# A change to a kernel

A Trainium2 kernel in raw Bass. Each change is traced through the code before it is run; then its result is given, and at the end why.

## The inputs

From the reference program:

~~~python
kernel_name = 'mk_lm_tower_d2_tok_ids256_r4_5f1791'
~~~

The reference program's inputs, by name, type and shape:

~~~text
x: int32 [128, 128]
fside_BS_outcomes: float32 [128, 128]
fside_BS_timestamps: float32 [128, 128]
L0_tok_h_q: float32 [25000, 64]
L0_tok_W_o: float32 [1]
L0_tok_W_dt: float32 [1]
L0_tok_W_proj_w: float32 [64, 66]
L0_tok_W_proj_b: float32 [64]
L0_tok_ln_g: float32 [64]
L0_tok_ln_b: float32 [64]
L0_attn_E: float32 [64, 256]
L0_attn_Dx: float32 [256, 64]
L0_attn_Dy: float32 [256, 64]
L0_ffn_gamma: float32 [64]
L0_ffn_beta: float32 [64]
L0_ffn_Wr: float32 [64, 8]
L0_ffn_br: float32 [8]
L0_ffn_W1: float32 [8, 64, 128]
L0_ffn_b1: float32 [8, 128]
L0_ffn_W2: float32 [8, 128, 64]
L0_ffn_b2: float32 [8, 64]
L1_attn_Wq: float32 [64, 64]
L1_attn_bq: float32 [64]
L1_attn_Wk: float32 [64, 64]
L1_attn_bk: float32 [64]
L1_attn_Wv: float32 [64, 64]
L1_attn_bv: float32 [64]
L1_attn_Wo: float32 [64, 64]
L1_attn_bo: float32 [64]
L1_ffn_Wg: float32 [64, 8]
L1_ffn_bg: float32 [8]
L1_ffn_W1: float32 [8, 64, 256]
L1_ffn_b1: float32 [8, 256]
L1_ffn_W2: float32 [8, 256, 64]
L1_ffn_b2: float32 [8, 64]
~~~

## The kernel

This version passes the check below. Parts that the changes do not touch are left out, as marked.

~~~python
from contextlib import ExitStack
import concourse.bass as bass
from concourse import mybir
ALU = mybir.AluOpType
ACT = mybir.ActivationFunctionType
AX = mybir.AxisListType
F32 = mybir.dt.float32
F32R = mybir.dt.float32r
I32 = mybir.dt.int32
U32 = mybir.dt.uint32
P = 128
G = 4
D = 64
N = 256
NCH = N // P
NE = 8
GT = G * P
# ... lines 18 to 23 left out
        self.eng, self.sem, self.n = eng, sem, 0
# ... lines 25 to 34 left out
def tower(nc, a, out):
# ... lines 36 to 41 left out
    with ctx:
        def sb(name, shape, dt=F32):
            return ctx.enter_context(nc.sbuf_tensor(name, shape, dt))
        def ps(name, shape):
            return ctx.enter_context(nc.psum_tensor(name, shape, F32))
        def sem(name):
            return ctx.enter_context(nc.semaphore(name))
# ... lines 49 to 59 left out
        w.et = sb("et", [P, NCH, D])
        w.decay = sb("decay", [P, P])
        w.sel_in = sb("sel_in", [P, G, G])
# ... lines 63 to 89 left out
def _setup(nc, a, w, B, NQ, stage):
    def sb(name, shape, dt=F32):
        return stage.enter_context(nc.sbuf_tensor(name, shape, dt))
    def sem(name):
        return stage.enter_context(nc.semaphore(name))
# ... lines 95 to 99 left out
    dx2 = sb("st_dx2", [P, NCH, 2 * D])
    dy2 = sb("st_dy2", [P, NCH, 2 * D])
# ... lines 102 to 152 left out
    for half in range(2):
        rows = slice(half * D, half * D + D)
        loads += [
            (w1a[rows, :].rearrange("d (e h) -> d e h", e=NE), a["L0_ffn_W1"].rearrange("e d h -> d e h")),
            (w1b[rows, :].rearrange("d (e h) -> d e h", e=NE), a["L1_ffn_W1"].rearrange("e d h -> d e h")),
            (w.f0_b2[rows, :], a["L0_ffn_b2"].rearrange("(p two) d -> two d p", two=2)[half]),
            (w.f1_b2[rows, :], a["L1_ffn_b2"].rearrange("(p two) d -> two d p", two=2)[half]),
# ... lines 160 to 166 left out
    with nc.Block() as block:
# ... lines 168 to 173 left out
        def _(pool):
            own = Order(pool, g_order)
            nc.gpsimd.memset(w.ident[:], 1.0).then_inc(g_order, own.one())
            nc.gpsimd.memset(w.sel_in[:], 1.0).then_inc(g_order, own.one())
# ... lines 178 to 188 left out
            nc.gpsimd.affine_select(out=w.sel_in[:], in_=w.sel_in[:], compare_op=ALU.is_equal, fill=0.0,
# ... lines 190 to 199 left out
        def _(pe):
# ... lines 201 to 206 left out
            for c in range(NCH):
# ... lines 208 to 232 left out
        def _(dve):
# ... lines 234 to 238 left out
            nc.vector.tensor_scalar(w.f0_wr[:], wr0[:], gamma[:, 0:1], None, ALU.mult).then_inc(order, own.one())
# ... lines 240 to 250 left out
            nc.vector.tensor_copy(w.et[:], bank[2][:, 0:P].rearrange("p (c d) -> p c d", c=NCH)).then_inc(order, own.one())
# ... lines 252 to 259 left out
            nc.vector.tensor_tensor(w.f0_b1[:, :, 0], bank[4][:, 0:NE], w.f0_b1[:, :, 0], ALU.add).then_inc(order, own.one())
            nc.vector.tensor_tensor(w.f0_br[:], bank[4][:, NE:2 * NE], w.f0_br[:], ALU.add).then_inc(order, own.one())
            nc.vector.tensor_scalar(w1a[:], w1a[:], gamma[:, 0:1], None, ALU.mult).then_inc(order, own.one())
# ... lines 263 to 271 left out
            nc.vector.tensor_scalar(w.feat_all[:, :, 0], w.feat_all[:, :, 0], w_feat[:, 0:1], None,
                                    ALU.mult).then_inc(order, own.one())
            nc.vector.tensor_scalar(w.feat_all[:, :, 1], w.feat_all[:, :, 1], w_feat[:, 1:2], None,
                                    ALU.mult).then_inc(order, own.one())
# ... lines 276 to 293 left out
            yield from iteration(pair * 2 + u, u)
    for it in range(NG, NG + lanes - 1):
        yield from iteration(it, it % 2)
def some(count):
    return not (isinstance(count, int) and count <= 0)
def held(eng, value):
    return value if isinstance(value, int) else eng.snap(value)
def parity_count(g, q, each):
    return each * (g // 2 + 1) if isinstance(g, int) else g * (each // 2) + (each - q * (each // 2))
def wide(ap, n):
    return ap.unsqueeze(2).to_broadcast([ap.shape[0], ap.shape[1], n])
# ... lines 305 to 311 stand in the diff
def _layer0(nc, a, w, NG, stage, out):
    def sb(name, shape, dt=F32):
        return stage.enter_context(nc.sbuf_tensor(name, shape, dt))
    def ps(name, shape):
        return stage.enter_context(nc.psum_tensor(name, shape, F32))
    def sem(name):
        return stage.enter_context(nc.semaphore(name))
    xin = [sb(f"xin{q}", [P, G, D + 4]) for q in range(2)]
    idx_g = sb("idx_g", [P, 2, G], I32)
    xt = sb("xt", [D + 3, GT])
    st = {k: sb(f"st{k}", [P, G, 2]) for k in range(1, 6)}
# ... lines 323 to 325 left out
    nb = {k: sb(f"nb{k}", [P, G]) for k in range(1, 6)}
    z = {k: sb(f"z{k}", [P, G, D]) for k in range(1, 6)}
    vn = {k: sb(f"vn{k}", [P, G]) for k in (2, 5)}
    rn = {k: sb(f"rn{k}", [P, G]) for k in (2, 5)}
    rr5 = sb("rr5", [P, G])
    zg = sb("zg", [P, G, D])
    h0 = sb("h0", [P, G, D])
    h1 = sb("h1", [P, G, D])
    lnv = sb("lnv", [P, G, D])
    split = {k: sb(f"split{k}", [P, G, 2 * D], F32R) for k in (2, 3, 5)}
    et_in = sb("et_in", [P, GT], F32R)
# ... lines 337 to 348 stand in the diff
    ix, ixf = sb("ix", [P, G, NE], U32), sb("ixf", [P, G, 2])
    gap, th, wt2 = sb("gap", [P, G]), sb("th", [P, G]), sb("wt2", [P, G, 2])
    eq = sb("eq", [P, 2, G, NE])
    gate = sb("gate", [P, G, NE])
    gt = sb("gt", [G * NE, P])
    wb = [sb(f"wb{q}", [P, NE // 2, GT]) for q in range(2)]
    hid = sb("hid", [P, 2, 2, GT])
    part = sb("part", [P, 2, GT])
    acc = sb("acc", [P, GT])
    p_t, p_tm, p_gr = ps("p_t", [P, 512]), ps("p_tm", [P, 2 * G, D]), ps("p_gr", [P, 512])
    p_u, p_h, p_y = ps("p_u", [P, NCH, GT]), ps("p_h", [P, 2, GT]), ps("p_y", [P, GT])
    gathered = [sem(f"gathered{q}") for q in range(2)]
    idx_ready, feat_ready = sem("idx_ready"), sem("feat_ready")
    t1_ready, xt_ready, proj_ready = sem("t1_ready"), sem("xt_ready"), sem("proj_ready")
    stats = {k: sem(f"stats{k}") for k in range(1, 6)}
    rstd = {k: sem(f"rstd{k}") for k in range(1, 6)}
    bias = {k: sem(f"bias{k}") for k in range(1, 6)}
    z_ready = {k: sem(f"z_ready{k}") for k in range(1, 6)}
    vn_ready = {k: sem(f"vn_ready{k}") for k in (2, 5)}
    rn_ready = {k: sem(f"rn_ready{k}") for k in (2, 5)}
    h0_ready, lnv_ready = sem("h0_ready"), sem("lnv_ready")
# ... lines 370 to 376 stand in the diff
    logit_psum, gap_ready, th_ready = sem("logit_psum"), sem("gap_ready"), sem("th_ready")
    gate_ready, gt_psum, gt_stored = sem("gate_ready"), sem("gt_psum"), sem("gt_stored")
    wb_loaded = [sem(f"wb_loaded{q}") for q in range(2)]
    up_psum, hid_ready, down_psum = sem("up_psum"), sem("hid_ready"), sem("down_psum")
    part_ready, acc_ready, tf_ready, h2_ready = sem("part_ready"), sem("acc_ready"), sem("tf_ready"), sem("h2_ready")
    d_own, a_own, p_own, t_own, s_own = sem("d_own"), sem("a_own"), sem("p_own"), sem("t_own"), sem("s_own")
    ones_ready = sem("ones_ready")
    stored = sem("stored")
    NPAIR = NE // 2
    def ahead(g, n):
        return min(g + n, NG) if isinstance(g, int) else g + n
    def seqs(g):
        return w.h_all[:, bass.ds(g * G, G), :]
    with nc.Block() as block:
        @block.gpsimd
        def _(pool):
# ... lines 393 to 396 left out
            def power(k, src):
                nc.gpsimd.tensor_tensor(ve[k][:], src, w.eps[:], ALU.add).then_inc(p_own, own.one())
                pool.wait_ge(p_own, own.n)
            for step, g, q in turns(pool, TF + 1, NG, own):
                if step == GATHER:
                    if some(g - 1):
# ... lines 403 to 417 left out
                if step == Z1:
                    pool.wait_ge(z_ready[1], g + 1)
                    nc.gpsimd.tensor_tensor(zg[:], z[1][:], rows(w.lng[:], G), ALU.mult).then_inc(p_own, own.one())
                    pool.wait_ge(p_own, own.n)
                    nc.gpsimd.tensor_tensor(h0[:], zg[:], rows(w.lnb[:], G), ALU.add).then_inc(h0_ready, 1)
                if step in (E2, V5):
                    k = {E2: 2, V5: 5}[step]
                    pool.wait_ge(vn_ready[k], g + 1)
                    power(k, vn[k][:])
                    nc.gpsimd.tensor_tensor(rn[k][:], ve[k][:], w.mhalf[:], ALU.pow).then_inc(rn_ready[k], 1)
                if step == T2:
# ... lines 429 to 437 stand in the diff
                        pool.wait_ge(part_ready, g * NPAIR + (p + 1))
                        ins = nc.gpsimd.tensor_tensor(acc[:], acc[:], part[:, p % 2, :], ALU.add)
                        ins.then_inc(acc_ready, 1)
                        if p < NPAIR - 1:
                            if some(g * (NPAIR - 1) + p):
                                pool.wait_ge(acc_ready, g * (NPAIR - 1) + p)
        @block.tensor
        def _(pe):
            own = Order(pe, t_own)
            def transposes(src, width):
                for j in range(G):
# ... lines 449 to 453 left out
            def down(g, p):
                pe.wait_ge(hid_ready, g * NE + (2 * p + 2))
                if some(g * NPAIR + p):
                    pe.wait_ge(part_ready, g * NPAIR + p)
                for half in range(2):
                    last = nc.tensor.matmul(p_y[half * D:half * D + D, :], w.f0_w2[:, 2 * p + half, 0, :],
                                            hid[:, p % 2, half, :], start=True, stop=True)
                last.then_inc(down_psum, 1)
            pe.wait_ge(ones_ready, 1)
            for step, g, q in turns(pe, TF + 1, NG, own):
# ... lines 464 to 473 left out
                if step in (T2, T3, T4):
                    k = {T2: 2, T3: 3, T4: 5}[step]
                    pe.wait_ge(split_ready[k], g + 1)
                    if step == T3:
                        pe.wait_ge(xt_ready, ahead(g, T3 // K + 1))
                    if step == T4:
                        pe.wait_ge(in_ready[3], ahead(g, 2))
                    transposes(lambda j: split[k][:, j, :].bitcast(F32), P).then_inc(t_ready[k], 1)
                if step == U:
                    pe.wait_ge(in_ready[2], g + 1)
                    for c in range(NCH):
                        cols = slice(c * P, (c + 1) * P)
# ... lines 486 to 495 stand in the diff
                    for j in range(G):
                        last = nc.tensor.matmul(p_gr[:, j * P:(j + 1) * P], w.sel_out[:, j, :], r_c[:],
                                                start=True, stop=True)
                    last.then_inc(r_psum, 1)
                if step == GRAM:
                    pe.wait_ge(x_ready, g + 1)
# ... lines 502 to 508 stand in the diff
                    pe.wait_ge(pm_ready, g + 1)
                    pe.wait_ge(lnv_ready, g + 1)
                    for j in range(G):
                        last = nc.tensor.matmul(p_gr[:, j * D:(j + 1) * D], pm[:, j * P:(j + 1) * P], lnv[:, j, :],
                                                start=True, stop=True)
                    last.then_inc(a_ready, 1)
                if step == Y:
                    pe.wait_ge(in_ready[3], g + 1)
                    pe.wait_ge(r_ready, ahead(g, 2))
                    for c in range(NCH):
                        cols = slice(c * P, (c + 1) * P)
                        last = stacked(p_u[:, c, :], w.dy_hi[:, cols], w.dy_lo[:, cols], at_in[:])
                    last.then_inc(y_psum, 1)
                if step == V:
                    pe.wait_ge(y_ready, g + 1)
                    for j in range(G):
                        for c in range(NCH):
                            last = nc.tensor.matmul(p_u[:, 1, j * D:(j + 1) * D], y[:, c, j * P:(j + 1) * P], w.et[:, c, :],
                                                    start=(c == 0), stop=(c == NCH - 1))
                    last.then_inc(v_ready, 1)
                if step == GATE:
                    pe.wait_ge(in_ready[5], g + 1)
                    pe.wait_ge(y_ready, ahead(g, 2))
                    for j in range(G):
                        last = nc.tensor.matmul(p_u[:, 0, j * NE:(j + 1) * NE],
# ... lines 534 to 540 left out
                if step in (F0, F1, F2, F3, F4):
# ... lines 542 to 544 left out
                    if p < NPAIR:
                        for half in range(2):
                            cols = slice((2 * p + half) * P, (2 * p + half + 1) * P)
                            last = stacked(p_h[:, half, :], w.f0_w1_hi[:, cols], w.f0_w1_lo[:, cols], xs[q][:])
                            last.then_inc(up_psum, 1)
                if step == TF:
                    pe.wait_ge(acc_ready, g * (NPAIR - 1) + (NPAIR - 1))
# ... lines 552 to 554 left out
        def _(act):
# ... lines 556 to 561 left out
            nc.scalar.activation(th[:], w.eps[:], ACT.Gelu).then_inc(a_own, own.one())
            act.wait_ge(a_own, own.n)
            for step, g, q in turns(act, TF + 1, NG, own):
# ... lines 565 to 574 left out
                if step == Z3:
                    act.wait_ge(bias[3], g + 1)
                    normalise(3, lambda j: p_gr[:, j * D:(j + 1) * D], rs[3], nb[3])
                if step == H1:
                    act.wait_ge(bias[4], g + 1)
                    normalise(4, lambda j: p_u[:, 1, j * D:(j + 1) * D], rs[4], nb[4])
# ... lines 581 to 583 left out
                if step in (T2, T3, T4):
                    k, dst = {T2: (2, et_in), T3: (3, at_in), T4: (5, xs[q])}[step]
                    act.wait_ge(t_ready[k], g + 1)
                    nc.scalar.activation(dst[:], p_t[:], ACT.Identity).then_inc(in_ready[k], 1)
                if step == U:
                    act.wait_ge(u_psum, g + 1)
                    nc.scalar.activation(u[:], p_u[:], ACT.Relu).then_inc(u_ready, 1)
                if step == R:
                    act.wait_ge(r_psum, g + 1)
                    nc.scalar.activation(ab[:], p_gr[:], ACT.Copy, scale=DECAY).then_inc(ab_ready, 1)
# ... lines 594 to 596 left out
                if step == WT:
                    act.wait_ge(gt_psum, g + 1)
                    if some(g * 16):
                        act.wait_ge(gt_stored, g * 16)
                    nc.scalar.activation(gt[:], p_tm[0:G * NE, 0:2, :].rearrange("p a d -> p (a d)"), ACT.Identity).then_inc(a_own, own.one())
                    if some((g - 1) * NPAIR):
                        act.wait_ge(part_ready, (g - 1) * NPAIR)
                    act.wait_ge(a_own, own.n)
                    act.dma_start(w.gates[0][:, bass.ds(g * GT, GT)].rearrange("e (j t) -> j e t", j=G),
                                  gt[:]).then_inc(gt_stored, 16)
                if step in (F0, F1, F2, F3):
                    p = step - F0
                    for half in range(2):
                        e = 2 * p + half
                        act.wait_ge(up_psum, g * NE + (e + 1))
                        nc.scalar.activation(hid[:, p % 2, half, :], p_h[:, half, :], ACT.Gelu,
                                             bias=w.f0_b1[:, e, 0:1]).then_inc(hid_ready, 1)
        @block.vector
        def _(dve):
# ... lines 616 to 624 left out
            def offset(k, scale):
                nc.vector.scalar_tensor_tensor(nb[k][:], st[k][:, :, 0], -1.0, scale[:], ALU.mult,
                                               ALU.mult).then_inc(bias[k], 1)
            def normal_variance(k):
                nc.vector.tensor_tensor(vn[k][:], rs[k][:], rs[k][:], ALU.mult).then_inc(d_own, own.one())
                dve.wait_ge(d_own, own.n)
                nc.vector.tensor_tensor(vn[k][:], vn[k][:], st[k][:, :, 1], ALU.mult).then_inc(vn_ready[k], 1)
# ... lines 632 to 638 left out
            for step, g, q in turns(dve, TF + 1, NG, own):
# ... lines 640 to 645 left out
                if step == A:
                    dve.wait_ge(a_ready, g + 1)
                    moments(3, lambda j: p_gr[:, j * D:(j + 1) * D])
                if step == V:
                    dve.wait_ge(v_ready, g + 1)
                    moments(4, lambda j: p_u[:, 1, j * D:(j + 1) * D])
# ... lines 652 to 663 left out
                if step == Z5:
                    dve.wait_ge(rn_ready[5], g + 1)
                    nc.vector.tensor_tensor(rr5[:], rs[5][:], rn[5][:], ALU.mult).then_inc(d_own, own.one())
# ... lines 667 to 672 left out
                if step == S:
                    dve.wait_ge(s_ready, g + 1)
                    nc.vector.tensor_copy(s_c[:], p_u[0:G, 0, 0:P]).then_inc(d_own, own.one())
                    dve.wait_ge(d_own, own.n)
                    nc.vector.tensor_tensor_scan(m_c[:], s_c[:], s_c[:], 0.0, ALU.max, ALU.max).then_inc(d_own, own.one())
                    for _ in range(4):
                        dve.wait_ge(d_own, own.n)
                        nc.vector.tensor_scalar(sig[:, 1:P + 1], m_c[:], DECAY / TINY, None, ALU.mult).then_inc(d_own, own.one())
                        dve.wait_ge(d_own, own.n)
                        nc.vector.scalar_tensor_tensor(m_c[:], sig[:, 0:P], DECAY, s_c[:], ALU.min, ALU.add).then_inc(d_own, own.one())
                    dve.wait_ge(d_own, own.n)
                    nc.vector.tensor_scalar(m_c[:], m_c[:], TINY, None, ALU.max).then_inc(d_own, own.one())
                    dve.wait_ge(d_own, own.n)
                    nc.vector.reciprocal(r_c[:], m_c[:]).then_inc(r_ready, 1)
                if step == R:
                    dve.wait_ge(ab_ready, g + 1)
                    nc.vector.tensor_tensor(d_in[:], u[:], rows(p_gr[:], NCH), ALU.mult).then_inc(d_own, own.one())
                    dve.wait_ge(d_own, own.n)
# ... lines 691 to 697 stand in the diff
                    dve.wait_ge(gram_ready, g + 1)
                    nc.vector.tensor_tensor(pm[:].rearrange("p (j t) -> p j t", j=G),
                                            p_gr[:].rearrange("p (j t) -> p j t", j=G),
# ... lines 701 to 707 stand in the diff
                    nc.vector.tensor_tensor(seqs(g), seqs(g), z[4][:], ALU.add).then_inc(d_own, own.one())
                if step == GATE:
                    dve.wait_ge(logit_psum, g + 1)
                    nc.vector.tensor_tensor(logits[:], p_u[:, 0, 0:G * NE].rearrange("p (j e) -> p j e", j=G),
                                            rows(w.f0_br[:], G), ALU.add).then_inc(d_own, own.one())
                    dve.wait_ge(d_own, own.n)
                    for j in range(G):
                        last = nc.vector.max(top[:, j, :], logits[:, j, :])
                    last.then_inc(d_own, own.one())
                    dve.wait_ge(d_own, own.n)
                    nc.vector.tensor_tensor(gap[:], top[:, :, 0], top[:, :, 1], ALU.subtract).then_inc(gap_ready, 1)
                if step == W:
# ... lines 720 to 729 left out
                    nc.vector.tensor_scalar(wt2[:, :, 0], th[:], 0.5, 0.5, ALU.mult, ALU.add).then_inc(d_own, own.one())
                    nc.vector.tensor_scalar(wt2[:, :, 1], th[:], -0.5, 0.5, ALU.mult, ALU.add).then_inc(d_own, own.one())
                    dve.wait_ge(d_own, own.n)
                    for k in range(2):
                        nc.vector.tensor_tensor(eq[:, k, :, :], eq[:, k, :, :], wide(wt2[:, :, k], NE),
                                                ALU.mult).then_inc(d_own, own.one())
                    dve.wait_ge(d_own, own.n)
                    nc.vector.tensor_tensor(gate[:], eq[:, 0, :, :], eq[:, 1, :, :], ALU.add).then_inc(gate_ready, 1)
                if step in (F1, F2, F3, F4):
                    p = step - F1
                    dve.wait_ge(down_psum, g * NPAIR + (p + 1))
                    if p == 0:
                        dve.wait_ge(wb_loaded[q], parity_count(g, q, 32))
                        if some(g):
                            dve.wait_ge(tf_ready, g)
                    elif p == NPAIR - 1:
                        if some(g * (NPAIR - 1) + (p - 2)):
                            dve.wait_ge(acc_ready, g * (NPAIR - 1) + (p - 2))
                    dst = part[:, p % 2, :] if p else acc[:]
                    nc.vector.scalar_tensor_tensor(dst, p_y[:], w.f0_b2[:, p:p + 1], wb[q][:, p, :], ALU.add,
                                                   ALU.mult).then_inc(part_ready, 1)
                if step == TF:
                    dve.wait_ge(tf_ready, g + 1)
                    halves = p_t[:].rearrange("p (j two d) -> p two j d", j=G, two=2)
                    nc.vector.tensor_tensor(seqs(g), seqs(g), halves[:, 0], ALU.add).then_inc(d_own, own.one())
                    dve.wait_ge(d_own, own.n)
                    nc.vector.tensor_tensor(seqs(g), seqs(g), halves[:, 1], ALU.add).then_inc(h2_ready, 1)
        @block.sync
        def _(sp):
            own = Order(sp, s_own)
            for step, g, q in turns(sp, TF + 1, NG, own):
                if step == WT:
                    cols = bass.ds(held(sp, g * GT), GT)
                    sp.wait_ge(gt_stored, g * 16 + 16)
                    for half in range(2):
                        src = w.gates[0].rearrange("(p two) t -> two p t", two=2)[half][:, cols]
                        sp.dma_start(wb[q][half * D:half * D + D, :, :],
                                     src.unsqueeze(0).to_broadcast([D, NPAIR, GT])).then_inc(wb_loaded[q], 16)
            if out is not None:
# ... lines 769 to 778 stand in the diff
    def ps(name, shape):
        return stage.enter_context(nc.psum_tensor("l1_" + name, shape, F32))
    def sem(name):
        return stage.enter_context(nc.semaphore("l1_" + name))
    st = {k: sb(f"st{k}", [P, G, 2]) for k in range(2)}
    bn = {k: sb(f"bn{k}", [P, G, 6]) for k in range(2)}
    ve = {k: sb(f"ve{k}", [P, G]) for k in range(2)}
    rs = {k: sb(f"rs{k}", [P, G]) for k in range(2)}
    nb = {k: sb(f"nb{k}", [P, G]) for k in range(2)}
    z = {k: sb(f"z{k}", [P, G, D]) for k in range(2)}
    offset0 = sb("offset0", [P, G])
    h3 = sb("h3", [P, G, D])
    split = {k: sb(f"split{k}", [P, G, 2 * D], F32R) for k in range(2)}
    xa = sb("xa", [P, GT], F32R)
    xs = [sb(f"xs{q}", [P, GT], F32R) for q in range(2)]
    qt, kt = sb("qt", [D, GT]), sb("kt", [D, GT])
    vp = sb("vp", [P, G, D + 2])
    top_s, nmax, total = sb("top_s", [P, G]), sb("nmax", [P, G]), sb("total", [P, G])
    prob, pt = sb("prob", [P, GT]), sb("pt", [P, GT])
    live, coef = sb("live", [P, G, 2]), sb("coef", [P, G])
    inv = sb("inv", [P, G])
    o = sb("o", [P, G, D])
    logits, top = sb("logits", [P, G, NE]), sb("top", [P, G, NE])
    ix, ixf = sb("ix", [P, G, NE], U32), sb("ixf", [P, G, 2])
    gap, th, wt2 = sb("gap", [P, G]), sb("th", [P, G]), sb("wt2", [P, G, 2])
    eq = sb("eq", [P, 2, G, NE])
# ... lines 805 to 811 stand in the diff
    p_h, p_y = ps("p_h", [P, 2, 2, GT]), ps("p_y", [P, GT])
    stats = {k: sem(f"stats{k}") for k in range(2)}
    rstd = {k: sem(f"rstd{k}") for k in range(2)}
    bias = {k: sem(f"bias{k}") for k in range(2)}
    z_ready = {k: sem(f"z_ready{k}") for k in range(2)}
    split_ready = {k: sem(f"split_ready{k}") for k in range(2)}
    t_ready = {k: sem(f"t_ready{k}") for k in range(2)}
    in_ready = {k: sem(f"in_ready{k}") for k in range(2)}
    qk_psum, v_psum, q_ready, k_ready, v_ready = (sem(n) for n in ("qk_psum", "v_psum", "q_ready", "k_ready", "v_ready"))
    score_psum, top_ready, prob_ready, pt_psum, pt_ready = (
        sem(n) for n in ("score_psum", "top_ready", "prob_ready", "pt_psum", "pt_ready"))
    hb_ready, o_psum, h3_ready = sem("hb_ready"), sem("o_psum"), sem("h3_ready")
    logit_psum, gap_ready, th_ready = sem("logit_psum"), sem("gap_ready"), sem("th_ready")
    gate_ready, gt_psum, gt_stored = sem("gate_ready"), sem("gt_psum"), sem("gt_stored")
    wb_loaded = [sem(f"wb_loaded{q}") for q in range(2)]
    up_psum, hid_ready, down_psum = sem("up_psum"), sem("hid_ready"), sem("down_psum")
    part_ready, acc_ready, tf_ready, h4_ready = sem("part_ready"), sem("acc_ready"), sem("tf_ready"), sem("h4_ready")
    d_own, a_own, p_own, t_own, s_own = sem("d_own"), sem("a_own"), sem("p_own"), sem("t_own"), sem("s_own")
    stored = sem("stored")
# ... lines 831 to 837 stand in the diff
    def ahead(g, n):
        return min(g + n, NG) if isinstance(g, int) else g + n
    with nc.Block() as block:
        @block.gpsimd
        def _(pool):
            own = Order(pool, p_own)
            for step, g, q in turns(pool, M_TF + 1, NG, own):
                if step in (L_STATS, M_STATS):
                    k = (L_STATS, M_STATS).index(step)
                    pool.wait_ge(stats[k], g + 1)
                    nc.gpsimd.tensor_tensor(ve[k][:], st[k][:, :, 1], w.eps[:], ALU.add).then_inc(p_own, own.one())
                    pool.wait_ge(p_own, own.n)
                    nc.gpsimd.tensor_tensor(rs[k][:], ve[k][:], w.mhalf[:], ALU.pow).then_inc(rstd[k], 1)
# ... lines 851 to 859 stand in the diff
                            if some(g * (NPAIR - 1) + p):
                                pool.wait_ge(acc_ready, g * (NPAIR - 1) + p)
        @block.tensor
        def _(pe):
            own = Order(pe, t_own)
            def transposes(src):
                for j in range(G):
                    last = nc.tensor.transpose(p_t[:, j * P:(j + 1) * P], src(j), w.ident[:])
                return last
            def stacked(dst, hi, lo, moving):
                nc.tensor.matmul(dst, hi, moving, start=True, stop=False)
                return nc.tensor.matmul(dst, lo, moving, start=False, stop=True)
            for step, g, q in turns(pe, M_TF + 1, NG, own):
                if step in (L_T, M_T):
                    k = (L_T, M_T).index(step)
# ... lines 875 to 878 left out
                if step == L_QKV:
                    pe.wait_ge(in_ready[0], g + 1)
                    stacked(p_sc[:], w.wqk_hi[:], w.wqk_lo[:], xa[:]).then_inc(qk_psum, 1)
                    for j in range(G):
                        last = nc.tensor.matmul(p_gr[:, j * (D + 2):(j + 1) * (D + 2)],
                                                xa[:, j * P:(j + 1) * P].bitcast(F32), w.wv2[:], start=True, stop=True)
                    last.then_inc(v_psum, 1)
                if step == L_SCORE:
# ... lines 887 to 892 left out
                if step == L_PT:
                    pe.wait_ge(prob_ready, g + 1)
                    transposes(lambda j: prob[:, j * P:(j + 1) * P]).then_inc(pt_psum, 1)
                if step == L_OUT:
                    pe.wait_ge(pt_ready, g + 1)
                    pe.wait_ge(v_ready, g + 1)
                    for j in range(G):
                        last = nc.tensor.matmul(p_gr[:, j * D:(j + 1) * D], pt[:, j * P:(j + 1) * P], vp[:, j, 0:D],
                                                start=True, stop=True)
                    last.then_inc(o_psum, 1)
                if step == M_GATE:
                    pe.wait_ge(in_ready[1], g + 1)
                    pe.wait_ge(v_ready, ahead(g, 2))
                    for j in range(G):
                        last = nc.tensor.matmul(p_gr[:, j * NE:(j + 1) * NE],
# ... lines 908 to 928 stand in the diff
                        p, c = divmod(s, CH)
                        for half in range(2):
                            at = (2 * p + half) * H1 + c * P
                            last = stacked(p_h[:, s % 2, half, :], w.f1_w1_hi[:, at:at + P], w.f1_w1_lo[:, at:at + P],
                                           xs[q][:])
                            last.then_inc(up_psum, 1)
                if step == M_TF:
                    pe.wait_ge(acc_ready, g * (NPAIR - 1) + (NPAIR - 1))
                    pe.wait_ge(pt_ready, ahead(g, M_TF // K))
                    transposes(lambda j: acc[q][:, j * P:(j + 1) * P]).then_inc(tf_ready, 1)
        @block.scalar
        def _(act):
            own = Order(act, a_own)
            for step, g, q in turns(act, M_TF + 1, NG, own):
                if step in (L_Z, M_Z):
                    k = (L_Z, M_Z).index(step)
                    act.wait_ge(bias[k], g + 1)
                    offset = nb[k]
                    if step == L_Z:
# ... lines 948 to 955 left out
                if step in (L_T, M_T):
                    k, dst = ((0, xa), (1, xs[q]))[step == M_T]
                    act.wait_ge(t_ready[k], g + 1)
                    nc.scalar.activation(dst[:], p_t[:], ACT.Identity).then_inc(in_ready[k], 1)
                if step == L_QKV:
                    act.wait_ge(qk_psum, g + 1)
                    nc.scalar.activation(qt[:], p_sc[0:D, :], ACT.Identity, bias=w.bqk[0:D, :]).then_inc(q_ready, 1)
                if step == L_EXP:
                    act.wait_ge(top_ready, g + 1)
                    for j in range(G):
                        tile = slice(j * P, (j + 1) * P)
                        last = nc.scalar.activation(prob[:, tile], p_sc[:, tile], ACT.Exp, bias=nmax[:, j:j + 1],
                                                    scale=float(D) ** -0.5, accum_out=total[:, j:j + 1])
                    last.then_inc(prob_ready, 1)
                if step == L_PT:
                    act.wait_ge(pt_psum, g + 1)
                    nc.scalar.activation(pt[:], p_t[:], ACT.Identity).then_inc(pt_ready, 1)
# ... lines 973 to 979 stand in the diff
                    nc.scalar.activation(gt[:], p_gr[0:G * NE, 0:P], ACT.Identity).then_inc(a_own, own.one())
                    if some((g - 1) * NPAIR):
                        act.wait_ge(part_ready, (g - 1) * NPAIR)
# ... lines 983 to 994 stand in the diff
        @block.vector
        def _(dve):
            own = Order(dve, d_own)
            for step, g, q in turns(dve, M_TF + 1, NG, own):
                if step in (L_STATS, M_STATS):
                    k = (L_STATS, M_STATS).index(step)
                    if k:
                        dve.wait_ge(h3_ready, g + 1)
                    for j in range(G):
                        src = h3[:, j, :] if k else w.h_all[:, bass.ds(g * G + j, 1), :]
                        last = nc.vector.bn_stats(bn[k][:, j, :], src)
                    last.then_inc(d_own, own.one())
                    dve.wait_ge(d_own, own.n)
                    for j in range(G):
                        last = nc.vector.bn_aggr(st[k][:, j, :], bn[k][:, j, :])
                    last.then_inc(stats[k], 1)
                if step in (L_Z, M_Z):
                    k = (L_Z, M_Z).index(step)
# ... lines 1013 to 1020 stand in the diff
                    nc.vector.tensor_tensor(split[k][:, :, D:2 * D], z[k][:], split[k][:, :, 0:D].bitcast(F32),
                                            ALU.subtract).then_inc(split_ready[k], 1)
                if step == L_QKV:
                    dve.wait_ge(qk_psum, g + 1)
                    nc.vector.tensor_scalar(kt[:], p_sc[D:P, :], w.bqk[D:P, :], None, ALU.add).then_inc(k_ready, 1)
                    dve.wait_ge(v_psum, g + 1)
                    nc.vector.tensor_tensor(vp[:], p_gr[:, 0:G * (D + 2)].rearrange("p (j d) -> p j d", j=G),
                                            rows(w.bv2[:], G), ALU.add).then_inc(v_ready, 1)
                if step == L_SCORE:
                    dve.wait_ge(score_psum, g + 1)
                    nc.vector.reduce_max(top_s[:], p_sc[:].rearrange("p (j t) -> p j t", j=G), AX.X).then_inc(d_own, own.one())
                    dve.wait_ge(d_own, own.n)
                    nc.vector.tensor_scalar(nmax[:], top_s[:], -float(D) ** -0.5, None, ALU.mult).then_inc(top_ready, 1)
                if step == L_PT:
# ... lines 1035 to 1039 left out
                    nc.vector.tensor_tensor(coef[:], live[:, :, 0], live[:, :, 1], ALU.mult).then_inc(d_own, own.one())
                    dve.wait_ge(d_own, own.n)
                    nc.vector.tensor_tensor(coef[:], coef[:], inv[:], ALU.mult).then_inc(d_own, own.one())
                    dve.wait_ge(d_own, own.n)
                if step == L_OUT:
                    dve.wait_ge(o_psum, g + 1)
                    nc.vector.tensor_tensor(o[:], p_gr[:, 0:G * D].rearrange("p (j d) -> p j d", j=G),
                                            wide(coef[:], D), ALU.mult).then_inc(d_own, own.one())
                    dve.wait_ge(d_own, own.n)
                    dve.wait_ge(hb_ready, g + 1)
                    nc.vector.tensor_tensor(h3[:], seqs(g), o[:], ALU.add).then_inc(h3_ready, 1)
                    nc.vector.tensor_tensor(seqs(g), seqs(g), o[:], ALU.add).then_inc(d_own, own.one())
                if step == M_GATE:
                    dve.wait_ge(logit_psum, g + 1)
                    nc.vector.tensor_tensor(logits[:], p_gr[:, 0:G * NE].rearrange("p (j e) -> p j e", j=G),
                                            rows(w.f1_br[:], G), ALU.add).then_inc(d_own, own.one())
                    dve.wait_ge(d_own, own.n)
                    for j in range(G):
                        last = nc.vector.max(top[:, j, :], logits[:, j, :])
# ... lines 1059 to 1064 stand in the diff
                    dve.wait_ge(d_own, own.n)
                    nc.vector.tensor_copy(ixf[:], ix[:, :, 0:2]).then_inc(d_own, own.one())
                    dve.wait_ge(d_own, own.n)
# ... lines 1068 to 1074 stand in the diff
                    dve.wait_ge(d_own, own.n)
                    for k in range(2):
                        nc.vector.tensor_tensor(eq[:, k, :, :], eq[:, k, :, :], wide(wt2[:, :, k], NE),
# ... lines 1078 to 1085 stand in the diff
                        if some(g - 1):
                            dve.wait_ge(tf_ready, g - 1)
                    elif p == NPAIR - 1:
                        if some(g * (NPAIR - 1) + (p - 2)):
                            dve.wait_ge(acc_ready, g * (NPAIR - 1) + (p - 2))
                    dst = part[:, p % 2, :] if p else acc[q][:]
                    nc.vector.scalar_tensor_tensor(dst, p_y[:], w.f1_b2[:, p:p + 1], wb[q][:, p, :], ALU.add,
                                                   ALU.mult).then_inc(part_ready, 1)
                if step == M_TF:
                    dve.wait_ge(tf_ready, g + 1)
                    halves = p_t[:].rearrange("p (j two d) -> p two j d", j=G, two=2)
                    nc.vector.tensor_tensor(seqs(g), seqs(g), halves[:, 0], ALU.add).then_inc(d_own, own.one())
                    dve.wait_ge(d_own, own.n)
                    nc.vector.tensor_tensor(seqs(g), seqs(g), halves[:, 1], ALU.add).then_inc(h4_ready, 1)
        @block.sync
# ... lines 1101 to 1107 stand in the diff
                        src = w.gates[1].rearrange("(p two) t -> two p t", two=2)[half][:, cols]
                        sp.dma_start(wb[q][half * D:half * D + D, :, :],
                                     src.unsqueeze(0).to_broadcast([D, NPAIR, GT])).then_inc(wb_loaded[q], 16)
                if step == M_TF:
                    sp.wait_ge(h4_ready, g + 1)
                    sp.dma_start(out[bass.ds(g * G, G), :, :].rearrange("b t d -> t b d"), seqs(g)).then_inc(stored, 16)
            sp.wait_ge(stored, 16 * NG)
def kernel(**inputs):
    import numpy as _np
    import concourse.bacc as _bacc
    from concourse import mybir as _mybir
    from concourse.bass_utils import run_bass_kernel_spmd as _run
# ... lines 1120 to 1129 left out
~~~

## The check

Each version is built for the chip and then run in the instruction-level simulator with its race detector on. The run must end, and the outputs must be finite and agree with the reference within bounds. A version can fail by a data race, a semaphore race, a deadlock, NaN or inf, wrong values, a read of memory that it has not written, or a refusal by the build. The simulator fills memory that was never written with NaN and refuses most reads of bytes that still belong to an earlier tile.

## Change 1, to the kernel above

~~~diff
--- before.py
+++ after.py
@@ -305,7 +305,7 @@
 def rows(ap, n):
     return ap.unsqueeze(1).to_broadcast([ap.shape[0], n, ap.shape[1]])
 (GATHER, _1, T1, PROJ, Z1, STATS2, E2, D2,
- T2, U, S, _11, R, _13, GRAM, _15,
+ T2, U, S, R, _12, _13, GRAM, _15,
  A, Z3, D3, T3, Y, V, H1, STATS5,
  V5, Z5, D5, _27, T4, GATE, W, WT,
  _32, F0, F1, F2, F3, F4, SUM, TF) = range(40)
@@ -337,12 +337,11 @@
     at_in = sb("at_in", [P, GT], F32R)
     xs = [sb(f"xs{q}", [P, GT], F32R) for q in range(2)]
     u = sb("u", [P, NCH, GT])
-    usum = sb("usum", [P, GT])
     m_c, r_c, s_c = (sb(n, [G, P]) for n in ("m_c", "r_c", "s_c"))
     sig = sb("sig", [G, P + 1])
     ab = sb("ab", [P, GT])
     d_in = sb("d_in", [P, NCH, GT])
-    x = sb("x", [P, NCH, GT])
+    x = [sb(f"x{q}", [P, NCH, GT]) for q in range(2)]
     pm = sb("pm", [P, GT])
     y = sb("y", [P, NCH, GT])
     logits, top = sb("logits", [P, G, NE]), sb("top", [P, G, NE])
@@ -370,7 +369,7 @@
     split_ready = {k: sem(f"split_ready{k}") for k in (2, 3, 5)}
     t_ready = {k: sem(f"t_ready{k}") for k in (2, 3, 5)}
     in_ready = {k: sem(f"in_ready{k}") for k in (2, 3, 5)}
-    u_psum, u_ready, usum_ready = sem("u_psum"), sem("u_ready"), sem("usum_ready")
+    u_psum, u_ready = sem("u_psum"), sem("u_ready")
     s_ready, r_ready, r_psum, ab_ready = sem("s_ready"), sem("r_ready"), sem("r_psum"), sem("ab_ready")
     x_ready, gram_ready, pm_ready, a_ready = sem("x_ready"), sem("gram_ready"), sem("pm_ready"), sem("a_ready")
     y_psum, y_ready, v_ready, h1_ready = sem("y_psum"), sem("y_ready"), sem("v_ready"), sem("h1_ready")
@@ -429,9 +428,6 @@
                     pool.wait_ge(z_ready[2], g + 1)
                     pool.wait_ge(rn_ready[2], g + 1)
                     nc.gpsimd.tensor_tensor(lnv[:], z[2][:], wide(rn[2][:], D), ALU.mult).then_inc(lnv_ready, 1)
-                if step == U:
-                    pool.wait_ge(u_ready, g + 1)
-                    nc.gpsimd.tensor_tensor(usum[:], u[:, 0, :], u[:, 1, :], ALU.add).then_inc(usum_ready, 1)
                 if step in (F2, F3, F4, SUM):
                     p = {F2: 1, F3: 2, F4: 3, SUM: 4}[step] - 1
                     if p:
@@ -486,10 +482,11 @@
                         last = stacked(p_u[:, c, :], w.dx_hi[:, cols], w.dx_lo[:, cols], et_in[:])
                     last.then_inc(u_psum, 1)
                 if step == S:
-                    pe.wait_ge(usum_ready, g + 1)
-                    for j in range(G):
-                        last = nc.tensor.matmul(p_u[0:G, 0, 0:P], w.sel_in[:, j, :], usum[:, j * P:(j + 1) * P],
-                                                start=(j == 0), stop=(j == G - 1))
+                    pe.wait_ge(u_ready, g + 1)
+                    for j in range(G):
+                        for c in range(NCH):
+                            last = nc.tensor.matmul(p_u[0:G, 0, 0:P], w.sel_in[:, j, :], u[:, c, j * P:(j + 1) * P],
+                                                    start=(j + c == 0), stop=(j == G - 1 and c == NCH - 1))
                     last.then_inc(s_ready, 1)
                 if step == R:
                     pe.wait_ge(r_ready, g + 1)
@@ -502,7 +499,7 @@
                     for j in range(G):
                         tile = slice(j * P, (j + 1) * P)
                         for c in range(NCH):
-                            last = nc.tensor.matmul(p_gr[:, tile], x[:, c, tile], x[:, c, tile],
+                            last = nc.tensor.matmul(p_gr[:, tile], x[q][:, c, tile], x[q][:, c, tile],
                                                     start=(c == 0), stop=(c == NCH - 1))
                     last.then_inc(gram_ready, 1)
                 if step == A:
@@ -691,7 +688,7 @@
                     for c in range(NCH):
                         for j in range(G):
                             tile = slice(j * P, (j + 1) * P)
-                            last = nc.vector.tensor_tensor_scan(x[:, c, tile], ab[:, tile], d_in[:, c, tile], 0.0,
+                            last = nc.vector.tensor_tensor_scan(x[q][:, c, tile], ab[:, tile], d_in[:, c, tile], 0.0,
                                                                 ALU.mult, ALU.add)
                     last.then_inc(x_ready, 1)
                 if step == GRAM:
@@ -701,7 +698,7 @@
                                             rows(w.decay[:], G), ALU.mult).then_inc(pm_ready, 1)
                 if step == Y:
                     dve.wait_ge(y_psum, g + 1)
-                    nc.vector.scalar_tensor_tensor(y[:], p_u[:], 0.0, x[:], ALU.max, ALU.mult).then_inc(y_ready, 1)
+                    nc.vector.scalar_tensor_tensor(y[:], p_u[:], 0.0, x[q][:], ALU.max, ALU.mult).then_inc(y_ready, 1)
                 if step == H1:
                     dve.wait_ge(z_ready[4], g + 1)
                     nc.vector.tensor_tensor(h1[:], seqs(g), z[4][:], ALU.add).then_inc(h1_ready, 1)
@@ -769,10 +766,11 @@
                 sp.wait_ge(h2_ready, NG)
                 sp.dma_start(out.rearrange("b t d -> t b d"), w.h_all[:]).then_inc(stored, 16)
                 sp.wait_ge(stored, 16)
-(L_STATS, L_Z, L_T, L_QKV, L_SCORE, L_EXP, L_PT, L_OUT,
- _M8, M_STATS, M_Z, _M11, M_T, M_GATE, M_W, M_WB,
- _M16, _M17, _M18, _M19, M_F0, _M21, _M22, _M23,
- _M24, _M25, _M26, _M27, M_FLAST, M_SUM, _M30, _M31, M_TF) = range(33)
+(L_STATS, L_Z, L_D, L_T, L_QKV, L_SCORE, L_EXP, _L7,
+ L_PT, L_OUT, M_STATS, M_Z, M_D, M_T, M_GATE, M_W,
+ M_WT, _M17, _M18, _M19, M_F0, _M21, _M22, _M23,
+ _M24, _M25, _M26, _M27, _M28, M_FLAST, M_SUM, _M31,
+ _M32, _M33, M_TF) = range(35)
 def _layer1(nc, a, w, NG, stage, out):
     def sb(name, shape, dt=F32):
         return stage.enter_context(nc.sbuf_tensor("l1_" + name, shape, dt))
@@ -805,7 +803,7 @@
     gate = sb("gate", [P, G, NE])
     gt = sb("gt", [G * NE, P])
     wb = [sb(f"wb{q}", [P, NE // 2, GT]) for q in range(2)]
-    hid = sb("hid", [P, 2, 2, GT])
+    hid = sb("hid", [P, 4, 2, GT])
     part = sb("part", [P, 2, GT])
     acc = [sb(f"acc{q}", [P, GT]) for q in range(2)]
     p_t, p_sc, p_gr = ps("p_t", [P, 512]), ps("p_sc", [P, 512]), ps("p_gr", [P, 512])
@@ -831,7 +829,7 @@
     NPAIR = NE // 2
     CH = w.f1_w2.shape[2]
     NST = NPAIR * CH
-    assert M_FLAST == M_F0 + NST
+    assert M_FLAST == M_F0 + NST + 1
     H1 = CH * P
     def seqs(g):
         return w.h_all[:, bass.ds(g * G, G), :]
@@ -851,9 +849,9 @@
                 if step == L_T:
                     pool.wait_ge(z_ready[0], g + 1)
                     nc.gpsimd.tensor_tensor(seqs(g), seqs(g), rows(w.bo[:], G), ALU.add).then_inc(hb_ready, 1)
-                if M_F0 + 2 < step <= M_SUM and (step - M_F0) % CH == 1 % CH:
-                    p = (step - M_F0) // CH - 1
-                    if p:
+                if M_F0 < step <= M_SUM and (step - M_F0 - 2) % CH == 0:
+                    p = (step - M_F0 - 2) // CH - 1
+                    if p > 0:
                         pool.wait_ge(part_ready, g * NPAIR + (p + 1))
                         nc.gpsimd.tensor_tensor(acc[q][:], acc[q][:], part[:, p % 2, :], ALU.add).then_inc(acc_ready, 1)
                         if p < NPAIR - 1:
@@ -908,21 +906,21 @@
                                                 xs[q][:, j * P:(j + 1) * P].bitcast(F32), w.f1_wr[:],
                                                 start=True, stop=True)
                     last.then_inc(logit_psum, 1)
-                if step == M_W:
+                if step == M_WT:
                     pe.wait_ge(gate_ready, g + 1)
                     nc.tensor.transpose(p_gr[0:G * NE, 0:P], gate[:].rearrange("p g e -> p (g e)"),
                                         w.ident[:]).then_inc(gt_psum, 1)
                 if M_F0 <= step <= M_FLAST:
                     s = step - M_F0
-                    if s:
-                        p, c = divmod(s - 1, CH)
-                        pe.wait_ge(hid_ready, g * NST + s)
+                    if s >= 2:
+                        p, c = divmod(s - 2, CH)
+                        pe.wait_ge(hid_ready, g * NST + (s - 1))
                         if c == 0:
                             if some(g * NPAIR + p):
                                 pe.wait_ge(part_ready, g * NPAIR + p)
                         for half in range(2):
                             last = nc.tensor.matmul(p_y[half * D:half * D + D, :], w.f1_w2[:, 2 * p + half, c, :],
-                                                    hid[:, (s - 1) % 2, half, :], start=(c == 0), stop=(c == CH - 1))
+                                                    hid[:, (s - 2) % 4, half, :], start=(c == 0), stop=(c == CH - 1))
                         if c == CH - 1:
                             last.then_inc(down_psum, 1)
                     if s < NST:
@@ -973,7 +971,7 @@
                 if step == M_GATE:
                     act.wait_ge(gap_ready, g + 1)
                     nc.scalar.activation(th[:], gap[:], ACT.Tanh, scale=0.5).then_inc(th_ready, 1)
-                if step == M_W:
+                if step == M_WT:
                     act.wait_ge(gt_psum, g + 1)
                     if some(g * 16):
                         act.wait_ge(gt_stored, g * 16)
@@ -983,12 +981,12 @@
                     act.wait_ge(a_own, own.n)
                     act.dma_start(w.gates[1][:, bass.ds(g * GT, GT)].rearrange("e (j t) -> j e t", j=G),
                                   gt[:]).then_inc(gt_stored, 16)
-                if M_F0 <= step < M_FLAST:
+                if M_F0 <= step < M_F0 + NST:
                     s = step - M_F0
                     p, c = divmod(s, CH)
                     for half in range(2):
                         act.wait_ge(up_psum, g * (2 * NST) + (2 * s + half + 1))
-                        last = nc.scalar.activation(hid[:, s % 2, half, :], p_h[:, s % 2, half, :], ACT.Gelu,
+                        last = nc.scalar.activation(hid[:, s % 4, half, :], p_h[:, s % 2, half, :], ACT.Gelu,
                                                     bias=w.f1_b1[:, 2 * p + half, c:c + 1])
                         if half:
                             last.then_inc(hid_ready, 1)
@@ -1013,8 +1011,8 @@
                     dve.wait_ge(rstd[k], g + 1)
                     nc.vector.scalar_tensor_tensor(nb[k][:], st[k][:, :, 0], -1.0, rs[k][:], ALU.mult,
                                                    ALU.mult).then_inc(bias[k], 1)
-                if step in (L_T, M_T):
-                    k = (L_T, M_T).index(step)
+                if step in (L_D, M_D):
+                    k = (L_D, M_D).index(step)
                     dve.wait_ge(z_ready[k], g + 1)
                     nc.vector.tensor_copy(split[k][:, :, 0:D], z[k][:]).then_inc(d_own, own.one())
                     dve.wait_ge(d_own, own.n)
@@ -1059,6 +1057,7 @@
                     last.then_inc(d_own, own.one())
                     dve.wait_ge(d_own, own.n)
                     nc.vector.tensor_tensor(gap[:], top[:, :, 0], top[:, :, 1], ALU.subtract).then_inc(gap_ready, 1)
+                if step == M_W:
                     for j in range(G):
                         last = nc.vector.max_index(ix[:, j, :], top[:, j, :], logits[:, j, :])
                     last.then_inc(d_own, own.one())
@@ -1068,7 +1067,6 @@
                     for k in range(2):
                         nc.vector.tensor_tensor(eq[:, k, :, :], rows(w.iota_e[:], G), wide(ixf[:, :, k], NE),
                                                 ALU.is_equal).then_inc(d_own, own.one())
-                if step == M_W:
                     dve.wait_ge(th_ready, g + 1)
                     nc.vector.tensor_scalar(wt2[:, :, 0], th[:], 0.5, 0.5, ALU.mult, ALU.add).then_inc(d_own, own.one())
                     nc.vector.tensor_scalar(wt2[:, :, 1], th[:], -0.5, 0.5, ALU.mult, ALU.add).then_inc(d_own, own.one())
@@ -1078,8 +1076,8 @@
                                                 ALU.mult).then_inc(d_own, own.one())
                     dve.wait_ge(d_own, own.n)
                     nc.vector.tensor_tensor(gate[:], eq[:, 0, :, :], eq[:, 1, :, :], ALU.add).then_inc(gate_ready, 1)
-                if M_F0 < step <= M_FLAST and (step - M_F0) % CH == 0:
-                    p = (step - M_F0) // CH - 1
+                if M_F0 + CH < step <= M_FLAST and (step - M_F0 - 1) % CH == 0:
+                    p = (step - M_F0 - 1) // CH - 1
                     dve.wait_ge(down_psum, g * NPAIR + (p + 1))
                     if p == 0:
                         dve.wait_ge(wb_loaded[q], parity_count(g, q, 32))
@@ -1101,7 +1099,7 @@
         def _(sp):
             own = Order(sp, s_own)
             for step, g, q in turns(sp, M_TF + 1, NG, own):
-                if step == M_WB:
+                if step == M_WT:
                     cols = bass.ds(held(sp, g * GT), GT)
                     sp.wait_ge(gt_stored, g * 16 + 16)
                     for half in range(2):
~~~

### Trace

1. Hunks in order.
- Layer-0 steps: R goes from index 12 to 11.
- `usum` is dropped and `x` becomes two tensors.
- Semaphore `usum_ready` and the Pool add go.
- PE S now reads `u` with 8 matmuls into `p_u[0:G, 0, 0:P]`.
- GRAM, the scan and Y index `x[q]`.
- Layer-1 steps: 33 become 35, with L_D and M_D split off, M_WT at 16, M_FLAST 29, M_SUM 30, M_TF 34.
- `hid` goes from 2 to 4 slots and the assert gains +1.
- Pool accumulation gets a new step condition.
- PE M_WT takes over from M_W, and the down matmuls lag by two.
- ACT M_WT and `hid[:, s % 4]`.
- DVE L_D/M_D, index work moved to M_W, and a new step condition for `part`.
- SP M_WB becomes M_WT.

2. What is the order of steps? The body of `turns` is left out. The rows of eight, `T3 // K` and `lanes` indicate that step n runs in slot n % 8, lane n // 8, with group g in lane l at iteration g + l. Within a slot, the old code had one `x`, R at 12 (slot 4, lane 1) and Y at 20 (slot 4, lane 2). DVE R of g+1 overwrote the `x` that Y of g read, so Y had to come first: the deepest lane goes first. 33 and 35 steps both need 5 lanes.

3. Layer 0, S. PE waits `u_ready, g + 1`, which ACT raises after reading `p_u` and writing `u`; so both the source and the overwritten PSUM are ready. `start=(j + c == 0)` is true once and stop is true at j=3, c=1: one group of 8 matmuls. Operands are fp32 from SBUF. The next U write of `u` follows `u_psum`, raised by a later PE matmul; the Trainium skill's TensorE page has matmuls complete in program order, so S has finished reading. DVE's read of `u` in R is covered because PE GRAM waits `x_ready` before the next U.

4. Layer 0, R in slot 3. Is `p_gr` free of Z3 of the previous group? D3 (18: slot 2, lane 2) waits for z[3] on DVE before S (10: slot 2, lane 1) raises `r_ready`, and T3 (slot 3, lane 2) precedes R on PE. Free. `x[q]` of g is next written by g+2, an iteration after Y of g. PROJ's bank stands in left-out lines and is not judged.

5. Space. `x` adds 4096 bytes less 2048 for `usum`; layer-1 `hid` goes from 8 to 16 KiB. Growth is small and the total cannot be formed. Layer 1's PSUM is unchanged: 3 + 4 + 1 = 8 banks.

6. Layer-1 constants: old M_FLAST 28 = 20 + NST gives NST = 8 and CH = 2. New: 29 = 20 + 8 + 1, so the assert holds.

7. Up and down matmuls. At s=0,1 only up runs. At s=2 PE waits `hid_ready` 8g+1, downs hid[0], then writes p_h[0], whose s=0 read is thereby finished. At s=5 it waits 8g+4 and downs hid[3]. At s=8 it waits 8g+7 and downs hid[2] with p=3, c=0; s=9 waits 8g+8 and downs hid[3]. Group g+1's s=0 shares slot 4 with g's s=8 and follows it, so p_h[0] is free. ACT's hid[s % 4] overwrites s-4, downed at step s-2, before the `up_psum` of s. Counts close.

8. `p_y`. DVE steps satisfy `M_F0 + CH < step` and (step - 21) % 2 == 0: 23, 25, 27, 29, giving p = 0 to 3. Down c=1 of p=0 runs at s=3, step 23; of p=3 at s=9, step 29. PE's next `start` waits `part_ready`. This matches.

9. Pool steps: 22, 24, 26, 28, 30 give p = -1, 0, 1, 2, 3; `if p > 0` leaves 26, 28, 30. Per group `acc_ready` grows by 3, as M_TF's wait of 3g+3 expects.

10. Is `part[:, 1, :]` free when DVE writes it for p=1? Its previous reader is Pool's p=3 of the previous group. DVE's printed waits are `down_psum`, then for p=0 `wb_loaded` and `tf_ready, g - 1`, and for p=3 `acc_ready`. For p=1 there is only `down_psum`. So the order must come from elsewhere.
- Old: Pool p=3 of g was step 29, iteration g+3, slot 5. DVE p=1 of g+1 was step 24, lane 3, slot 0 of iteration g+4. M_TF of g was step 32, lane 4, slot 0 of g+4, hence first: DVE waited `tf_ready, g + 1`, raised by PE after `acc_ready` 3g+3. That ordered the read before the write.
- New: Pool p=3 of g is step 30, iteration g+3, slot 6. DVE p=1 of g+1 is step 25, slot 1 of g+4. M_TF of g is step 34, slot 2 of g+4. DVE now writes `part[:, 1, :]` before its wait on `tf_ready`.

11. Does another path order it? After slot 6 of g+3, Pool's next signal is `rstd[0]` of group g+4 (slot 0, lane 0). DVE takes it in L_Z at slot 1, lane 0, after lane 3's step 25. `hb_ready` of g+3 was raised at Pool slot 3, before the read. `acc_ready` reaches PE only in M_TF, slot 2, after PE's step 25. `down_psum` rests on `hid_ready` and `part_ready`, from ACT and DVE; ACT's printed waits before then carry nothing of Pool's p=3 add. DVE's step 23 of g+1 waits `tf_ready` g, covering only group g-1. A few L_PT lines on DVE are left out, but every Pool signal is printed and none fits. With g=0: Pool's third add reads part[1], DVE's p=1 for g=1 writes part[1], and DVE does not wait for `acc_ready` 3. The two are unordered. For p=2 (step 27, slot 3) M_TF has passed, so part[0] is safe.

12. Remaining places. `p_t`: L_PT slot 0, M_TF slot 2 (waits `pt_ready` g+4), L_T slot 3 after L_D, which follows DVE M_TF in slot 2. `p_gr`: L_OUT waits `pt_ready`, issued by ACT after its M_WT read; L_QKV follows `split_ready` after DVE's L_OUT read; M_GATE waits `v_ready` g+2. `wb[q]`: ACT's `part_ready` (g-1)*4 wait precedes the gate store that SP awaits. `acc[q]`: `tf_ready` g-1 is from slot 2 and step 23 is in slot 7. All waits point backward in the common order, so no cycle appears.

13. Weighing: the one fault found is the lost order between Pool's last read of `part[:, 1, :]` and DVE's p=1 write for the next group, caused by M_TF moving past step 25. In practice the read likely ends early, so values would stay right; a detector that follows semaphores should report it. The forecast is a data race.

Verdict before the run: it fails with a data race (chance of passing: 14 in 100).

### Result

The version failed with a data race.

~~~text
RaceCondition: Single-core race (core 0)
WRITE(l1_part) without proper synchronization with prior op READ(l1_part) which is Pool instruction #874, but this WRITE is only synchronized with Pool instructions through #871.
Prior Instruction I-3205 :  PL TensorTensor wait:S[l1_part_ready]>=4 out=[dt.float32@l1_acc0_set:[[512, 128], [1, 512]]] in=[dt.float32@l1_acc0_set:[[512, 128], [1, 512]], dt.float32@l1_part_set+512:[[1024, 128], [1, 512]]] op=AluOpType.add  update:S[l1_acc_ready]++1
Current Instruction I-4999 : DVE TensorScalarPtr wait:S[l1_down_psum]>=R[DVE_tmp_4996] out=[dt.float32@l1_part_set+512:[[1024, 128], [1, 512]]] in=[dt.float32@l1_p_y_set:[[512, 128], [1, 512]], dt.float32@f1_b2_set+1:[[4, 128], [1, 1]], dt.float32@l1_wb1_set+512:[[2048, 128], [1, 512]]] op0=AluOpType.add reverse0=False op1=AluOpType.mult reverse1=False apply_transpose=False is_tensor_scalar_addr=False is_scalar_tensor_tensor=True is_tensor_tensor_scan=False negate_second_output=False  update:S[l1_part_ready]++1
~~~

## Trying a fix

Steps 10 and 11 found it. The READ of `l1_part_set+512`, Pool #874 (I-3205, `l1_part_ready` >= 4), is the p=3 add of group 0. The WRITE, DVE I-4999, is p=1 of group 1. Its order stops at Pool #871; the branch needs its own `acc_ready` wait of 3g.

~~~diff
--- before.py
+++ after.py
@@ -1084,4 +1084,7 @@
                         if some(g - 1):
                             dve.wait_ge(tf_ready, g - 1)
+                    elif p == 1:
+                        if some(g * (NPAIR - 1)):
+                            dve.wait_ge(acc_ready, g * (NPAIR - 1))
                     elif p == NPAIR - 1:
                         if some(g * (NPAIR - 1) + (p - 2)):
~~~

For g=1 the new wait asks for 3 adds, the last being Pool's p=3 read of `part[:, 1, :]`. That add stands at slot 6 of the iteration before and needs only `part_ready` 4, so no cycle forms. Pool's next increment needs this DVE write, which follows the wait. p=2 and p=3 stay covered. The remaining risk is a fault first reached at M_TF, or one more register expression on DVE; both look small. Chance of passing: 88 in 100.

The patched version passed the check.

The run confirms that one DVE wait closes the race: every earlier group's add is counted before p=1 overwrites `part[:, 1, :]`. It cures the fault and keeps the new steps, the two `x` tensors and four `hid` slots. It gives up the unsafe overlap of that write with Pool's last add. No hunk was tested alone, and the patched version was not run on a chip.

## Why change 1 failed

The rule comes from the Trainium skill's architecture page: engines run in parallel and synchronize only through semaphores. Before the change, the DVE's `M_TF` wait on `tf_ready`, raised by PE after all of the group's adds, stood ahead of the next group's p=1 on the same queue, and no wait of p=1's own was needed. On a chip a late Pool add could take the next group's product, so the hazard is real; how often it would strike is not run.

The trace in hindsight. The forecast was right, by the true cause. Steps 10 and 11 decided it. Recounted: DVE steps 23, 25, 27, 29; Pool adds at 26, 28, 30; three `acc_ready` per group; NST 8, CH 2. The lane order of step 2 was inferred from the left-out `turns`; the message agrees with it. Step 4 leans on a left-out `D3` wait, and step 11 on some left-out `L_PT` lines, where the message shows that no ordering existed. The patched version adds only this wait, so the other doubts, bank reuse in step 12 and space in step 5, are settled for the check alone.

To carry over. When pipeline steps are renumbered, recount for each reused buffer which wait ordered the last reader before the next group's writer, especially where a wait for another purpose did so only by standing earlier on the same queue.
